# Pool engine's first-layer gather loop: zero fills of the expert hidden tiles between gather groups

A Trainium2 kernel in raw Bass, reviewed for correctness before it was run.

## The reference

~~~python
import numpy as np
import jax
import jax.numpy as jnp
def _softmax(x, axis=-1):
    return jax.nn.softmax(x, axis=axis)
def _gelu(x):
    return jax.nn.gelu(x, approximate=True)
def _silu(x):
    return jax.nn.silu(x)
def _sigmoid(x):
    return jax.nn.sigmoid(x)
def _layernorm(x, axis=-1, eps=1e-05):
    m = jnp.mean(x, axis=axis, keepdims=True)
    v = jnp.var(x, axis=axis, keepdims=True)
    return (x - m) / jnp.sqrt(v + eps)
def _scatter_add(tgt, idx, src, axis=0):
    return tgt.at[idx].add(src)
def _segment_sum(src, seg, n):
    return jax.ops.segment_sum(src, seg, n)
kernel_name = 'mk_gnn_ffn_d1_gnn_r8_e6029a'
def setup_inputs(seed: int=0):
    np.random.seed(seed)
    _w = jnp.asarray
    def _rec_inputs():
        import jax
        import jax.numpy as jnp
        _gk = jax.random.key(seed)
        x = -0.0003713 + 1 * jax.random.normal(jax.random.fold_in(_gk, 1), (12500, 256), jnp.float32)
        src = jax.random.randint(jax.random.fold_in(_gk, 2), (200000,), 0, 12500, jnp.int32)
        dst = jnp.minimum((12500 * jax.random.uniform(jax.random.fold_in(_gk, 3), (200000,)) ** 2.0).astype(jnp.int32), 99999)
        _o = jnp.argsort(dst, stable=True)
        src = src[_o]
        dst = dst[_o]
        edge_weight = jax.random.uniform(jax.random.fold_in(_gk, 12), (200000,), jnp.float32, 0.0, 0.999999)
        return (x, src, dst, edge_weight)
    x, src, dst, edge_weight = _rec_inputs()
    def _L0_gnn_setup():
        import jax, jax.numpy as jnp
        import numpy as np
        N_NODES = 6250
        N_EDGES = 200000
        F_IN = 256
        F_OUT = 256
        def _gcn_conv(x, src, dst, ew, W, b, n_nodes):
            xW = x @ W
            deg = jax.ops.segment_sum(ew, dst, num_segments=n_nodes) + 1.0
            dinv = jnp.where(deg > 0, jax.lax.rsqrt(deg), 0.0)
            norm = dinv[src] * ew * dinv[dst]
            agg = jax.ops.segment_sum(norm[:, None] * xW[src], dst, num_segments=n_nodes)
            agg = agg + (dinv * dinv)[:, None] * xW
            return agg + b
        key = jax.random.key(seed)
        ks = jax.random.split(key, 7)
        x = jax.random.normal(ks[0], (N_NODES, F_IN), dtype=jnp.float32)
        edge_index = jax.random.randint(ks[1], (2, N_EDGES), 0, N_NODES, dtype=jnp.int64)
        edge_weight = jax.random.uniform(ks[2], (N_EDGES,), dtype=jnp.float32)
        W1 = jax.random.normal(ks[3], (F_IN, F_OUT), dtype=jnp.float32) * (1.0 / np.sqrt(F_IN))
        b1 = jnp.zeros((F_OUT,), dtype=jnp.float32)
        W2 = jax.random.normal(ks[4], (F_OUT, F_OUT), dtype=jnp.float32) * (1.0 / np.sqrt(F_OUT))
        b2 = jnp.zeros((F_OUT,), dtype=jnp.float32)
        return {'x': x, 'edge_index': edge_index, 'edge_weight': edge_weight, 'W1': W1, 'b1': b1, 'W2': W2, 'b2': b2}
    _L0_gnn_all = _L0_gnn_setup()
    _L0_gnn_in = {k: v for k, v in _L0_gnn_all.items() if k in ('W1', 'b1', 'W2', 'b2')}
    del _L0_gnn_all
    def _L0_ffn_setup():
        import jax, jax.numpy as jnp
        import numpy as np
        NUM_EXPERTS = 8
        TOP_K = 2
        B, S, D = (8, 1024, 256)
        def _moe(tokens, router_w, w1, b1, w2, b2):
            N = tokens.shape[0]
            E = router_w.shape[0]
            logits = tokens.astype(jnp.float32) @ router_w.astype(jnp.float32).T
            probs = jax.nn.softmax(logits, axis=-1)
            rw, re = jax.lax.top_k(probs, TOP_K)
            if TOP_K > 1:
                rw = rw / jnp.maximum(rw.sum(-1, keepdims=True), 1e-12)
            rw = rw.astype(tokens.dtype)
            combine = jnp.zeros((N, E), tokens.dtype).at[jnp.arange(N)[:, None], re].set(rw)
            out = tokens
            for e in range(E):
                h = jax.nn.gelu(tokens @ w1[e] + b1[e], approximate=False)
                y = h @ w2[e] + b2[e]
                out = out + combine[:, e:e + 1] * y
            return out
        key = jax.random.key(seed)
        ks = jax.random.split(key, 4)
        scale = 1.0 / np.sqrt(D).astype(np.float32)
        return {'input_embeddings': jax.random.normal(ks[0], (B, S, D), jnp.float32), 'router_w': jax.random.normal(ks[1], (NUM_EXPERTS, D), jnp.float32) * scale, 'w1': jax.random.normal(ks[2], (NUM_EXPERTS, D, D), jnp.float32) * scale, 'b1': jnp.zeros((NUM_EXPERTS, D), jnp.float32), 'w2': jax.random.normal(ks[3], (NUM_EXPERTS, D, D), jnp.float32) * scale, 'b2': jnp.zeros((NUM_EXPERTS, D), jnp.float32)}
    _L0_ffn_all = _L0_ffn_setup()
    _L0_ffn_in = {k: v for k, v in _L0_ffn_all.items() if k in ('router_w', 'w1', 'b1', 'w2', 'b2')}
    del _L0_ffn_all
    return {'x': x, 'src': src, 'dst': dst, 'edge_weight': edge_weight, 'L0_gnn_W1': _L0_gnn_in['W1'], 'L0_gnn_b1': _L0_gnn_in['b1'], 'L0_gnn_W2': _L0_gnn_in['W2'], 'L0_gnn_b2': _L0_gnn_in['b2'], 'L0_ffn_router_w': _L0_ffn_in['router_w'], 'L0_ffn_w1': _L0_ffn_in['w1'], 'L0_ffn_b1': _L0_ffn_in['b1'], 'L0_ffn_w2': _L0_ffn_in['w2'], 'L0_ffn_b2': _L0_ffn_in['b2']}
def reference(x, src, dst, edge_weight, L0_gnn_W1, L0_gnn_b1, L0_gnn_W2, L0_gnn_b2, L0_ffn_router_w, L0_ffn_w1, L0_ffn_b1, L0_ffn_w2, L0_ffn_b2):
    import jax
    import jax.numpy as jnp
    def _L0_gnn_ref(x, edge_index, edge_weight, W1, b1, W2, b2):
        import jax, jax.numpy as jnp
        import numpy as np
        N_NODES = 6250
        N_EDGES = 200000
        F_IN = 256
        F_OUT = 256
        def _gcn_conv(x, src, dst, ew, W, b, n_nodes):
            xW = x @ W
            deg = jax.ops.segment_sum(ew, dst, num_segments=n_nodes) + 1.0
            dinv = jnp.where(deg > 0, jax.lax.rsqrt(deg), 0.0)
            norm = dinv[src] * ew * dinv[dst]
            agg = jax.ops.segment_sum(norm[:, None] * xW[src], dst, num_segments=n_nodes)
            agg = agg + (dinv * dinv)[:, None] * xW
            return agg + b
        src = edge_index[0]
        dst = edge_index[1]
        n = x.shape[0]
        h1 = jax.nn.relu(_gcn_conv(x, src, dst, edge_weight, W1, b1, n))
        h2 = jax.nn.relu(_gcn_conv(h1, src, dst, edge_weight, W2, b2, n))
        return h2
    def _L0_ffn_ref(input_embeddings, router_w, w1, b1, w2, b2):
        import jax, jax.numpy as jnp
        import numpy as np
        NUM_EXPERTS = 8
        TOP_K = 2
        B, S, D = (8, 1024, 256)
        def _moe(tokens, router_w, w1, b1, w2, b2):
            N = tokens.shape[0]
            E = router_w.shape[0]
            logits = tokens.astype(jnp.float32) @ router_w.astype(jnp.float32).T
            probs = jax.nn.softmax(logits, axis=-1)
            rw, re = jax.lax.top_k(probs, TOP_K)
            if TOP_K > 1:
                rw = rw / jnp.maximum(rw.sum(-1, keepdims=True), 1e-12)
            rw = rw.astype(tokens.dtype)
            combine = jnp.zeros((N, E), tokens.dtype).at[jnp.arange(N)[:, None], re].set(rw)
            out = tokens
            for e in range(E):
                h = jax.nn.gelu(tokens @ w1[e] + b1[e], approximate=False)
                y = h @ w2[e] + b2[e]
                out = out + combine[:, e:e + 1] * y
            return out
        b, s, d = input_embeddings.shape
        tokens = input_embeddings.reshape(b * s, d)
        return _moe(tokens, router_w, w1, b1, w2, b2).reshape(b, s, d)
    edge_index = jnp.stack([src, dst])
    x = x + _L0_gnn_ref(_layernorm(x, axis=-1), edge_index, edge_weight, L0_gnn_W1, L0_gnn_b1, L0_gnn_W2, L0_gnn_b2)
    x = x + _L0_ffn_ref(_layernorm(x, axis=-1)[None], L0_ffn_router_w, L0_ffn_w1, L0_ffn_b1, L0_ffn_w2, L0_ffn_b2)[0]
    return x
_drawn_inputs = setup_inputs
def setup_inputs(seed=0):
    import zlib
    import numpy as np
    out = dict(_drawn_inputs(seed))
    spreads = {'L0_gnn_b1': (0.0, 0.1),
     'L0_gnn_b2': (0.0, 0.1),
     'L0_ffn_b1': (0.0, 0.327),
     'L0_ffn_b2': (0.0, 0.1)}
    factors = {}
    for name, (base, spread) in spreads.items():
        noise = np.random.default_rng([zlib.crc32(name.encode()), seed]).standard_normal(out[name].shape)
        drawn = base * np.exp(spread * noise) if base else spread * noise
        out[name] = jnp.asarray(drawn.astype(out[name].dtype))
    for name, factor in factors.items():
        out[name] = (out[name] * factor).astype(out[name].dtype)
    return out
~~~

## The kernel before

This version passed the check below.

Parts that the change does not touch are left out, as marked.

~~~python
from contextlib import ExitStack
import concourse.bass as bass
from concourse import mybir
F32 = mybir.dt.float32
I32 = mybir.dt.int32
U32 = mybir.dt.uint32
ALU = mybir.AluOpType
ACT = mybir.ActivationFunctionType
AX = mybir.AxisListType
P = 128
N, D, NEDGE, NEXP = 12500, 256, 200000, 8
KD = D // P
NB = -(-N // P)
NP = NB * P
LAST = N - (NB - 1) * P
GE = 512
GT = GE // P
R = 4
MR = 5
NI = 98
NG = NI * R
NT = NG * GT
LO, HI = 16, 6
W = LO * HI
GQ = 98
GC = NG // GQ
FULLC = NEDGE // (GQ * GE)
REST = NEDGE - FULLC * GQ * GE
RESTQ, RESTE = REST // GE, REST % GE
PAD = P
DUMMY = PAD + NP
ACCW = DUMMY + P
DTOP, DNONE = NB + 1, NB
EPS = 1e-5
TINY = 1.2e-38
CH = 24
DT = 2
XS = 7
assert NG * GE >= NEDGE and FULLC == GC - 1 and R * GT == 16 and NI == NB == 2 * XS * (NI // (2 * XS))
def build(nc, x, src, dst, ew, gw1, gb1, gw2, gb2, rw, ew1, eb1, ew2, eb2, out):
    ctx = ExitStack()
    def sb(name, shape, dt=F32):
        return ctx.enter_context(nc.sbuf_tensor(name, shape, dt))
    def pb(name):
        return ctx.enter_context(nc.psum_tensor(name, [P, 512], F32))
    def sem(name):
        return ctx.enter_context(nc.semaphore(name))
    ytab = [nc.dram_tensor(f"ytab{l}", [NP + l * P, D], F32).ap() for l in range(2)]
    gtab = nc.dram_tensor("gtab", [3, NG], F32).ap()
    dtab = nc.dram_tensor("dtab", [2, P], F32).ap()
# ... lines 51 to 57 left out
    GW = GC * GE
# ... lines 59 to 84 left out
    TC = ACCW // LO
# ... lines 86 to 149 left out
    combT = sb("combT", [NEXP, P])
    hS = sb("hS", [P, 2, KD, P])
    part = [pb(f"part{i}") for i in range(2)]
    psG, psT = pb("psG"), pb("psT")
# ... lines 154 to 160 left out
    ps_tok, ps_lg, ps_comb = psT[:, 0:D], psT[:, D:D + NEXP], psT[0:NEXP, 384:512]
    held = {e: sem(f"held_{n}") for e, n in ((nc.vector, "dve"), (nc.scalar, "act"), (nc.tensor, "pe"), (nc.sync, "sp"), (nc.gpsimd, "pool"))}
    def hold(eng):
        eng.sem_inc(held[eng], 1)
# ... lines 165 to 199 left out
    s_y1out = [sem(f"s_y1out{i}") for i in range(XS)]
    s_msg = [sem(f"s_msg{r}") for r in range(MR)]
    s_sel = sem("s_sel")
    s_part = sem("s_part")
    s_added = sem("s_added")
    s_xfree = [sem(f"s_xfree{l}") for l in range(2)]
    s_xidx = [sem(f"s_xidx{l}") for l in range(2)]
    s_xmsg = [sem(f"s_xmsg{l}") for l in range(2)]
    s_xsel = [sem(f"s_xsel{l}") for l in range(2)]
    s_xpart = [sem(f"s_xpart{l}") for l in range(2)]
    s_xdone = [sem(f"s_xdone{l}") for l in range(2)]
    s_agg = [sem(f"s_agg{l}") for l in range(2)]
    s_lin = [sem(f"s_lin{l}") for l in range(2)]
    s_linD = [sem(f"s_linD{l}") for l in range(2)]
    s_y2 = sem("s_y2")
    s_y2T = sem("s_y2T")
    s_y2C = sem("s_y2C")
    s_y2out = sem("s_y2out")
    s_xl = [sem(f"s_xl{u}") for u in range(2)]
    s_x2 = sem("s_x2")
    s_ln = sem("s_ln")
    s_tok = sem("s_tok")
    s_tokT = sem("s_tokT")
    s_tokC = sem("s_tokC")
    s_front = sem("s_front")
    s_lg = sem("s_lg")
    s_lgD = sem("s_lgD")
    s_gap = sem("s_gap")
    s_th = sem("s_th")
    s_comb = sem("s_comb")
    s_combT = sem("s_combT")
    s_combC = sem("s_combC")
    s_b2 = sem("s_b2")
    s_bias = sem("s_bias")
    s_h = sem("s_h")
    s_gelu = sem("s_gelu")
    s_y = sem("s_y")
    s_yadd = sem("s_yadd")
    s_out = sem("s_out")
    block = ctx.enter_context(nc.Block())
    def words(eng, ap, n, low, high, why="they were worked out of node numbers below N, within these bounds"):
        _, v = nc.values_load_multi_w_load_instructions(ap, engines=[eng.engine], min_val=low, max_val=high,
                                                        skip_runtime_bounds_check_because=why)
        return v[0:n]
    def general(eng):
        return words(eng, tgeneral[0:1, 0:1], 1, 0, 1)[0]
    def bases_at(eng, at_row):
        return words(eng, tbase[0:1, bass.ds(at_row * R, R)], R, PAD - (W - LO), DUMMY - LO)
    C1, E1, C2, E2, ROW = range(5)
    def slot_word(eng, t, k):
        low, high = {C1: (PAD, DUMMY), E1: (0, NB + 1), C2: (PAD, DUMMY), E2: (0, NB + 1), ROW: (0, N - P)}[t]
        return words(eng, tslot[0:1, t, k - 1:k], 1, low, high)[0]
    class Slot:
        def __init__(self, k, u, pair=None, col=None, entry=None, row=None):
            self.k, self.u, self.pair = k, u, (k + u) // 2 if pair is None else pair
            self.col, self.entry, self.row = col, entry, row
    def late(eng, l, body):
        def places(n):
            if isinstance(n, int) and n == 0 and l == 1:
                return dict(col=PAD + N - P, entry=DTOP, row=N - P)
            c = n * -P + (NB - 1) * P
            return dict(col=c + PAD, entry=n * -1 + (NB - 1), row=c)
        for n in range(2):
            body(Slot(NI + 1 + n, (NI + 1 + n) % 2, **places(n)))
        with eng.Fori(1, NB // 2) as j:
            for u in range(2):
                body(Slot(j * 2 + (NI + 1 + u), (NI + 1 + u) % 2, pair=j + (NI // 2 + 1), **places(j * 2 + u)))
    def wait(eng, s, count):
        if not isinstance(count, int):
            eng.wait_ge(s, count)
        elif count > 0:
            eng.wait_ge(s, count)
    def stand(eng, slot):
        if not isinstance(slot.k, int):
            hold(eng)
    NTR = 4 * GC
    @block.sync
    def _(sp):
        sp.wait_ge(s_pads, 1)
        for dram, tile in ((dst, dst_i), (src, src_i), (ew, ew_g)):
            sp.dma_start(tile[:, 0:FULLC, :], dram[0:FULLC * GQ * GE].rearrange("(c q e) -> q c e", q=GQ, e=GE)).then_inc(s_edges, 16)
            tail = dram[FULLC * GQ * GE:FULLC * GQ * GE + RESTQ * GE]
            sp.dma_start(tile[0:RESTQ, FULLC, :], tail.rearrange("(q e) -> q e", e=GE)).then_inc(s_edges, 16)
            sp.dma_start(tile[RESTQ:RESTQ + 1, FULLC, 0:RESTE], dram[NEDGE - RESTE:NEDGE].rearrange("(a e) -> a e", a=1)).then_inc(s_edges, 16)
        sp.dma_start(ytab[1][NP:NP + P, :], xS[0][:, :]).then_inc(s_spare, 16)
        sp.wait_ge(s_gout, 3)
        with nc.allow_non_contiguous_dma(reason="784 words, once"):
            for n, t in enumerate((gmax, gbase, gextra)):
                sp.dma_start(gtab[n, :].rearrange("(c q) -> q c", q=GQ), t[:, :]).then_inc(s_grow, 16)
        sp.wait_ge(s_grow, 48)
        sp.dma_start(rows[:, :, :], gtab.rearrange("(o t) g -> o t g", o=1)).then_inc(s_gready, 16)
        def load_x(turn, j, k, n):
            sp.wait_ge(s_xused, (j + turn * (NB // XS)) * XS + k + 1)
            hold(sp)
            sp.dma_start(xin[0:n, k, :], x[bass.ds(j * (XS * P) + k * P, n), :]).then_inc(s_xin[k], 16)
        def store_y1(j, k):
            sp.wait_ge(s_y1, j * XS + k + 1)
            hold(sp)
            sp.dma_start(ytab[0][bass.ds(j * (XS * P) + k * P, P), :], y1[:, k, :]).then_inc(s_y1out[k], 16)
        with sp.Fori(0, NB // XS - 1) as j:
            for k in range(XS):
                load_x(0, j, k, P)
        for k in range(XS):
            load_x(0, NB // XS - 1, k, P if k < XS - 1 else LAST)
        for k in range(XS):
            load_x(1, 0, k, P)
        def turn(j, rows_of_last):
            for k in range(XS):
                store_y1(j - 1, k)
            for k in range(XS):
                sp.wait_ge(s_y1out[k], j * 16)
                hold(sp)
                load_x(1, j, k, P if k < XS - 1 else rows_of_last)
        with sp.Fori(1, NB // XS - 1) as j:
            turn(j, P)
        turn(NB // XS - 1, LAST)
        for k in range(XS):
            store_y1(NB // XS - 1, k)
        def further(l):
            with sp.Fori(0, NG) as g:
                sp.wait_ge(s_xfree[l], g + 1)
                hold(sp)
                sp.dma_start(xidx[:, :], srcT[:, bass.ds(g * GT, GT)]).then_inc(s_xidx[l], 16)
        def store_y2(s):
            sp.wait_ge(s_y2, s.k)
            wait(sp, s_y2out, s.k * 16 - 16)
            stand(sp, s)
            sp.dma_start(ytab[1][bass.ds(s.col - PAD, P), :], yS[s.u][:, :]).then_inc(s_y2out, 16)
        def load_x2(s):
            wait(sp, s_x2, s.k - 2)
            stand(sp, s)
            sp.dma_start(xS[s.u][:, :], x[bass.ds(s.row, P), :]).then_inc(s_xl[s.u], 16)
        def store_out(s):
            sp.wait_ge(s_yadd, s.k * NEXP)
            wait(sp, s_out, s.k * 16 - 16)
            stand(sp, s)
            sp.dma_start(out[bass.ds(s.row, P), :], res[s.u][:, :]).then_inc(s_out, 16)
        def both(s):
            load_x2(s)
            store_out(s)
        sp.wait_ge(s_tables, 1)
        for k in range(1, NI + 1):
            store_y2(Slot(k, k % 2, col=slot_word(sp, C1, k)))
        with sp.If(general(sp) > 0):
            further(0)
            late(sp, 0, store_y2)
            sp.wait_ge(s_y2out, (NI + NB) * 16)
            sp.wait_ge(s_y2C, NI + NB)
        sp.wait_ge(s_y2out, NI * 16)
        sp.wait_ge(s_y2C, NI)
        slots = {}
        for k in range(1, NI + 3):
            if k <= NI:
                slots[k] = Slot(k, k % 2, row=slot_word(sp, ROW, k))
                load_x2(slots[k])
            if k > 2:
                store_out(slots.pop(k - 2))
        with sp.If(general(sp) > 0):
            further(1)
            late(sp, 1, both)
            sp.wait_ge(s_out, (NI + NB) * 16)
        sp.wait_ge(s_out, NI * 16)
    @block.gpsimd
    def _(pool):
        pool.memset(ident[:, :], 0.0).then_inc(s_const, 1)
        pool.iota(iota[:, :], [[1, P]], base=0, channel_multiplier=0, allow_small_or_imprecise_dtypes=True).then_inc(s_const, 1)
        pool.wait_ge(s_const, 2)
        pool.affine_select(out=ident[:, :], in_=ident[:, :], compare_op=ALU.not_equal, fill=1.0, base=0,
                           pattern=[[-1, P]], channel_multiplier=1).then_inc(s_const, 1)
        pool.wait_ge(s_digits, 1)
        with pool.If(general(pool) > 0):
            with pool.Fori(0, NT // (2 * DT)) as j:
                for h in range(2):
                    pool.wait_ge(s_hieq, j * 2 + h + 1)
                    hold(pool)
                    pool.tensor_tensor(onehi[:, h, :, :], onehi[:, h, :, :],
                                       ewT[:, bass.ds((j * 2 + h) * DT, DT)].unsqueeze(2).broadcast_to([P, DT, NB]), ALU.mult)\
                        .then_inc(s_onehi, 1)
        with pool.Else():
            with pool.Fori(0, NI // 2) as j:
                for h in range(2):
                    pool.wait_ge(s_wheq, j * 2 + h + 1)
                    hold(pool)
                    pool.tensor_tensor(whi[:, h, :, :], whi[:, h, :, :],
                                       ewT[:, bass.ds((j * 2 + h) * R * GT, R * GT)].unsqueeze(2).broadcast_to([P, R * GT, HI]),
                                       ALU.mult).then_inc(s_whi, 1)
        for l in range(2):
            if l == 0:
                for k in range(XS):
                    pool.wait_ge(s_y1out[k], NB // XS * 16)
                pool.wait_ge(s_y1C, NB + XS)
            else:
                pool.wait_ge(s_y2out, NI * 16)
            for n in range(NG):
                q, g = l * NG + n, NG - 1 - n
                r = q % MR
                wait(pool, s_part, q - MR + 1)
                for j in range(GT):
                    pool.indirect_dma_start(msg[:, r * GT + j, :], None, ytab[l], bass.IndirectOffsetOnAxis(
                        ap=srcT[:, g * GT + j:g * GT + j + 1].bitcast(U32), axis=0)).then_inc(s_msg[r], 16)
            with pool.If(general(pool) > 0):
                pool.wait_ge(s_part, (l + 1) * NG)
                with pool.Fori(0, NG) as g:
                    pool.wait_ge(s_xidx[l], g * 16 + 16)
                    hold(pool)
                    for j in range(GT):
                        pool.indirect_dma_start(msg[:, j, :], None, ytab[l], bass.IndirectOffsetOnAxis(
                            ap=xidx[:, j:j + 1].bitcast(U32), axis=0)).then_inc(s_xmsg[l], 16)
                if l == 0:
                    pool.wait_ge(s_y2out, (NI + NB) * 16)
    @block.scalar
    def _(act):
        for l, (w, b) in enumerate(((gw1, gb1), (gw2, gb2))):
            act.dma_start(gw[l][:, :, :], w.rearrange("(k p) n -> p k n", p=P)).then_inc(s_wts, 16)
            act.dma_start(gb[l][:, :], b.rearrange("(o n) -> o n", o=1).broadcast_to([P, D])).then_inc(s_wts, 16)
        act.dma_start(rw_s, rw).then_inc(s_wts, 16)
        act.dma_start(b1_r, eb1.rearrange("e (k p) -> (e k) p", p=P)).then_inc(s_wts, 16)
        act.dma_start(b2_s[:, :], eb2).then_inc(s_wts, 16)
        act.dma_start(w1_s[:, :, :, :], ew1.rearrange("e (k p) n -> p e k n", p=P)).then_inc(s_wts, 16)
        act.dma_start(w2_s[:, :, :, :], ew2.rearrange("e (k p) n -> p e k n", p=P)).then_inc(s_wts, 16)
        for n in range(NTR):
            a, c = n // GC, n % GC
            tile = (dstT, relT, ewT, srcT)[a]
            act.wait_ge(s_edgeT, n + 1)
            act.activation(tile[:, c * GQ * GT:(c + 1) * GQ * GT].rearrange("p (q j) -> p j q", j=GT),
                           (psH[n % 2])[:, 0:GT * GQ].rearrange("p (j q) -> p j q", j=GT), ACT.Copy).then_inc(s_edgeC, 1)
        act.wait_ge(s_rwt, 1)
        act.activation(rwT[:, :, :].rearrange("p k e -> p (k e)"), psG[:, 0:KD * NEXP], ACT.Copy).then_inc(s_rwt, 1)
        act.activation(b1_s[:, :, :].rearrange("p e k -> p (e k)"), psG[:, 32:32 + NEXP * KD], ACT.Copy).then_inc(s_rwt, 1)
        act.wait_ge(s_var, 2)
        act.activation(dinv[:, 0:NB], dinv[:, 0:NB], ACT.Sqrt).then_inc(s_std, 1)
        act.activation(lnscale, lnscale, ACT.Sqrt).then_inc(s_std, 1)
        act.preload_act_table(ACT.Gelu)
        act.wait_ge(s_dinv, 1)
        with nc.allow_non_contiguous_dma(reason="256 words, once"):
            act.dma_start(dtab.rearrange("b p -> p b"), dinv[:, NB - 2:NB]).then_inc(s_dtab, 16)
        act.wait_ge(s_dtab, 16)
        top_rows = dtab.rearrange("b p -> (b p)")[LAST:LAST + P].rearrange("(p o) -> p o", o=1)
        act.dma_start(dinv[:, DTOP:DTOP + 1], top_rows).then_inc(s_dtab, 16)
        with act.Fori(0, NB // XS) as j:
            for k in range(XS):
                act.wait_ge(s_y1T, j * XS + k + 1)
                hold(act)
                act.activation(accT[:, :, bass.ds(j * (XS * P) + k * P + PAD, P)],
                               y1banks[k][:, 0:D].rearrange("p (k n) -> p k n", k=KD), ACT.Copy).then_inc(s_y1C, 1)
        def sums(l, s):
            wait(act, s_lin[l], s.k - 1)
            if l == 0:
                wait(act, s_y2C, s.k - 1)
            stand(act, s)
            act.activation(aggS[:, :, :], accT[:, :, bass.ds(s.col, P)], ACT.Copy).then_inc(s_agg[l], 1)
        def back(s):
            act.wait_ge(s_y2T, s.k)
            stand(act, s)
            act.activation(accT[:, :, bass.ds(s.col, P)], ps_tok.rearrange("p (k n) -> p k n", k=KD), ACT.Copy).then_inc(s_y2C, 1)
        def token(s):
            act.wait_ge(s_tokT, s.k)
            wait(act, s_h, (s.k - 2) * NEXP)
            wait(act, s_lg, s.k - 2)
            stand(act, s)
            act.activation(tokS[s.u][:, :, :], ps_tok.rearrange("p (k n) -> p k n", k=KD), ACT.Copy).then_inc(s_tokC, 1)
        def tanh(s):
            act.wait_ge(s_gap, s.k)
            wait(act, s_comb, s.k - 1)
            stand(act, s)
            act.activation(th[:, :], gap[:, :], ACT.Tanh, scale=0.5).then_inc(s_th, 1)
        def weightsT(s):
            act.wait_ge(s_combT, s.k)
            wait(act, s_b2, s.k - 1)
            stand(act, s)
            act.activation(combT[:, :], ps_comb, ACT.Copy).then_inc(s_combC, 1)
        def gelu(s, e):
            act.wait_ge(s_h, (s.k - 1) * NEXP + e + 1)
            wait(act, s_y, (s.k - 1) * NEXP + e - 1)
            stand(act, s)
            for m in range(KD):
                g = act.activation(hS[:, e % 2, m, :], psH[e % 2][:, m * P:(m + 1) * P], ACT.Gelu, bias=b1_s[:, e, m:m + 1])
            g.then_inc(s_gelu, 1)
        def late0(s):
            sums(0, s)
            back(s)
        def late1(s):
            sums(1, s)
            token(s)
            tanh(s)
            weightsT(s)
            for e in range(NEXP):
                gelu(s, e)
        act.wait_ge(s_tables, 1)
        for k in range(1, NI + 1):
            s = Slot(k, k % 2, col=slot_word(act, C1, k))
            act.wait_ge(s_added, k * R)
            sums(0, s)
            back(s)
        with act.If(general(act) > 0):
            act.wait_ge(s_xdone[0], 1)
            late(act, 0, late0)
        last = None
        for k in range(1, NI + 2):
            s = Slot(k, k % 2, col=slot_word(act, C2, k)) if k <= NI else None
            if last:
                gelu(last, 0)
                gelu(last, 1)
            if s:
                act.wait_ge(s_added, NG + k * R)
                sums(1, s)
            if last:
                weightsT(last)
                for e in range(2, NEXP - 1):
                    gelu(last, e)
            if s:
                token(s)
            if last:
                gelu(last, NEXP - 1)
            if s:
                tanh(s)
            last = s
        with act.If(general(act) > 0):
            act.wait_ge(s_xdone[1], 1)
            late(act, 1, late1)
    @block.tensor
    def _(pe):
        pe.sem_inc(s_degmm, 2)
        pe.wait_ge(s_const, 3)
        pe.wait_ge(s_chain, 6 + GC)
        for n in range(NTR):
            a, c = n // GC, n % GC
            tile = (dst_f, rel_g, ew_g, src_f)[a]
            if n >= 2:
                pe.wait_ge(s_edgeC, n - 1)
            for j in range(GT):
                t = pe.transpose(psH[n % 2][:, j * GQ:(j + 1) * GQ], tile[:, c, j * P:(j + 1) * P], ident[0:GQ, 0:GQ])
            t.then_inc(s_edgeT, 1)
        pe.wait_ge(s_wts, 9 * 16)
        for k in range(KD):
            pe.transpose(psG[:, k * NEXP:(k + 1) * NEXP], rw_s[:, k * P:(k + 1) * P], ident[0:NEXP, 0:NEXP])
        pe.transpose(psG[:, 32:32 + NEXP * KD], b1_r, ident[0:NEXP * KD, 0:NEXP * KD]).then_inc(s_rwt, 1)
        def deg_step(j, h, first, last):
            pe.wait_ge(s_onelo, j * 2 + h + 1)
            pe.wait_ge(s_onehi, j * 2 + h + 1)
            for k in range(DT):
                m = pe.matmul(psT[0:NB, 0:P], onehi[:, h, k, :], onelo[:, h, k, :], start=first and k == 0,
                              stop=last and k == DT - 1, skip_group_check=True)
            m.then_inc(s_degmm, 1)
        pe.wait_ge(s_digits, 1)
        with pe.If(general(pe) > 0):
            for h in range(2):
                deg_step(0, h, h == 0, False)
            with pe.Fori(1, NT // (2 * DT) - 1) as j:
                for h in range(2):
                    deg_step(j, h, False, False)
            for h in range(2):
                deg_step(NT // (2 * DT) - 1, h, False, h == 1)
        with pe.Else():
            with pe.Fori(0, NI // 2) as j:
                for h in range(2):
                    pe.wait_ge(s_wlo, j * 2 + h + 1)
                    pe.wait_ge(s_whi, j * 2 + h + 1)
                    hold(pe)
                    for r in range(R):
                        for k in range(GT):
                            m = pe.matmul(part[h][0:LO, r * HI:(r + 1) * HI], wlo[:, h, r * GT + k, :], whi[:, h, r * GT + k, :],
                                          start=(k == 0), stop=(k == GT - 1))
                    m.then_inc(s_wmm, 1)
            pe.wait_ge(s_wsum, 1)
            for k in range(P // LO):
                t = pe.transpose(psT[0:NB, k * LO:(k + 1) * LO], degw[:, 0, PAD // LO + k:DUMMY // LO:P // LO], ident[0:LO, 0:LO])
            t.then_inc(s_wsum, 1)
        pe.wait_ge(s_degT, 1)
        pe.transpose(psT[:, 128:128 + NB], degT, ident[0:NB, 0:NB]).then_inc(s_degT, 1)
        with pe.Fori(0, NB // XS) as j:
            for k in range(XS):
                pe.wait_ge(s_y1, j * XS + k + 1)
                pe.wait_ge(s_y1C, j * XS + k + 1)
                hold(pe)
                for m in range(KD):
                    t = pe.transpose(y1banks[k][:, m * P:(m + 1) * P], y1[:, k, m * P:(m + 1) * P], ident[:, :])
                t.then_inc(s_y1T, 1)
        pe.wait_ge(s_y1C, NB + XS)
        def sums(l, s, biases_behind=1):
            pe.wait_ge(s_agg[l], s.k)
            wait(pe, s_linD[l], s.k - 1)
            if l == 1:
                wait(pe, s_bias, s.k - biases_behind)
            stand(pe, s)
            for k in range(KD):
                m = pe.matmul(ps_lin, aggS[:, k, :], gw[l][:, k, :], start=(k == 0), stop=(k == KD - 1))
            m.then_inc(s_lin[l], 1)
        def turn_y2(s):
            pe.wait_ge(s_y2, s.k)
            wait(pe, s_y2C, s.k - 1)
            stand(pe, s)
            for k in range(KD):
                t = pe.transpose(psT[:, k * P:(k + 1) * P], yS[s.u][:, k * P:(k + 1) * P], ident[:, :])
            t.then_inc(s_y2T, 1)
        def turn_tok(s):
            pe.wait_ge(s_tok, s.k)
            wait(pe, s_tokC, s.k - 1)
            wait(pe, s_combC, s.k - 1)
            stand(pe, s)
            for k in range(KD):
# ... lines 601 to 631 left out
        def project(s, e):
# ... lines 633 to 635 left out
            for m in range(KD):
                mm = pe.matmul(psY[e % 2][:, 0:D], hS[:, e % 2, m, :], w2_s[:, e, m, :], start=(m == 0), stop=(m == KD - 1))
            mm.then_inc(s_y, 1)
        def products(slot, tile0, sel0):
# ... lines 640 to 644 left out
        def group(l, n):
            q, r = l * NG + n, n % R
            m = q % MR
            if l == 0 and n % 2 == 0:
                pe.wait_ge(s_msg[(q + 1) % MR], ((q + 1) // MR + 1) * (16 * GT))
            pe.wait_ge(s_msg[m], (q // MR + 1) * (16 * GT))
# ... lines 651 to 744 left out
    def _(v):
# ... lines 746 to 1060 left out
        for i in range(NI):
            s = Slot(i, i % 2, entry=slot_word(v, E1, i)) if i else None
            bases = bases_at(v, NI - 1 - i)
            for r in range(R):
                q = i * R + r
                add(q, bases[R - 1 - r])
                if q + R < NG:
                    selection(q + R)
                if s and r == 1:
                    linear(0, s)
                    table2(s)
# ... lines 1072 to 1137 left out
_INS = ["x", "src", "dst", "edge_weight", "L0_gnn_W1", "L0_gnn_b1", "L0_gnn_W2", "L0_gnn_b2",
        "L0_ffn_router_w", "L0_ffn_w1", "L0_ffn_b1", "L0_ffn_w2", "L0_ffn_b2"]
def kernel(**inputs):
# ... lines 1141 to 1145 left out
    for name in _INS:
        a = np.ascontiguousarray(inputs[name])
        arrays[f"in_{name}"] = a
        args.append(nc.dram_tensor(f"in_{name}", a.shape, mybir.dt.from_np(a.dtype), kind="ExternalInput").ap())
    out = nc.dram_tensor("out", [N, D], F32, kind="ExternalOutput").ap()
# ... lines 1151 to 1154 left out
~~~

## The change

While Pool issues the indirect gathers of the first graph layer, it also clears both halves of `hS` after every second group. The hidden tiles are idle throughout that layer, so the fills go into Pool time between descriptor batches and need no new buffer. The grouping by two matches the tensor engine, which takes first-layer groups in pairs. The second layer's gather and the expert stage stay as they were.

~~~diff
--- before.py
+++ after.py
@@ -396,8 +396,11 @@
                 wait(pool, s_part, q - MR + 1)
                 for j in range(GT):
                     pool.indirect_dma_start(msg[:, r * GT + j, :], None, ytab[l], bass.IndirectOffsetOnAxis(
                         ap=srcT[:, g * GT + j:g * GT + j + 1].bitcast(U32), axis=0)).then_inc(s_msg[r], 16)
+                if l == 0 and n % 2 == 1:
+                    for u in range(2):
+                        pool.memset(hS[:, u, :, :], 0.0)
             with pool.If(general(pool) > 0):
                 pool.wait_ge(s_part, (l + 1) * NG)
                 with pool.Fori(0, NG) as g:
                     pool.wait_ge(s_xidx[l], g * 16 + 16)
~~~

## The check

The check is the build for the chip, then a run in the instruction-level simulator with its race detector on. The run must end, and the outputs must be finite and agree with the reference within bounds. The ways it can end:

A. it passes
B. a data race: two accesses to the same memory (SBUF, PSUM or DRAM) that nothing orders, a PSUM bank conflict among them
C. a semaphore race: a wait that different increments can meet, or an increment or clear that is not ordered with a wait and can change what the wait sees
D. deadlock or hang: instructions wait on each other for ever, whether the build finds the cycle, the simulator stops, or the run times out
E. NaN or inf turns up in an output or on the way
F. wrong values: finite, but they differ from the reference by more than the check allows
G. a read of memory that was never written or still holds another tile's data, or an access out of bounds
H. the build refuses the kernel: no space, an operand or instruction that the hardware rules do not allow, or a check of the builder such as low-precision accumulation
I. the chip stops the program with an error

## The review, before the run

**What is added.** NG = 392, and `n % 2 == 1` holds 196 times, so layer 0 gains 392 Pool memsets. Each covers `hS[:, u, :, :]`, which is [128, 2, 128] fp32 in SBUF. The shape, dtype and engine are legal. The definition `sb("hS", [P, 2, KD, P])` fits the indices u = 0, 1. No PSUM is touched.

**Who else uses hS.** ACT writes it in `gelu` (`act.activation(hS[:, e % 2, m, :], ...)`). PE reads it in `project` (`pe.matmul(psY[e % 2][:, 0:D], hS[:, e % 2, m, :], ...)`). Both run only in the second-layer phase. No layer-0 reader appears in the code shown, and no alias of `hS` is visible. Each gelu rewrites both m halves before PE reads them, so the zeros never reach an output in a normal run. F and E look closed.

**Semaphore counts.** The memsets carry no `then_inc` and the change adds no wait. `s_msg[r]` still receives 16·GT per group, `s_part` is unchanged, and the ring wait `wait(pool, s_part, q - MR + 1)` keeps its numbers. PE's paired wait on `s_msg[(q + 1) % MR]` needs one group beyond the current one. The ring has MR = 5 slots, so Pool can still run ahead. No deadlock and no semaphore race come from this.

**Ordering of memset against gelu (least trust).** The last fills come at n = 391 of layer 0. ACT's first write to `hS` follows this chain:
- Pool's layer-1 gathers increment `s_msg`.
- PE's products lead to `s_part`, and the vector engine's adds lead to `s_added`.
- ACT's `sums(1, s)` leads to `s_agg`, then PE, and on through the token path to `s_h`.
- `act.wait_ge(s_h, (s.k - 1) * NEXP + e + 1)` then admits the gelu.

Every link is a semaphore except the first. What must be shown is that the memset has completed, and the memset signals nothing. The only thing tying it to the chain is that Pool's later `indirect_dma_start` calls stand behind it in program order.

The DMA's increment reports the landing of the gathered rows. It says nothing of an earlier Pool write to another buffer. The Trainium skill's GPSIMD Engine Reference says that consecutive Pool instructions are no barrier between the eight cores, and that completion reaches only those who wait on the instruction's own semaphore. Descriptor generation uses a pair of cores, while a 128-partition memset uses all eight.

After layer 0, Pool runs no compute instruction with an increment that could stand for the earlier ones. Only waits, a branch and DMAs follow in the ordinary path. `pool.wait_ge(s_y2out, NI * 16)` waits for SP's stores, which do not depend on the memsets.

The rest of the kernel treats completion as something to be waited for, even on one engine. Pool runs `pool.wait_ge(s_const, 2)` between its own memset of `ident` and `affine_select`. ACT waits on its own `s_y2C` before it reads `accT` again. A checker strict enough to need those waits has no edge from these memsets to the gelu writes or to PE's reads.

**Memset against memset.** The fill at n = 3 overwrites the fill at n = 1 with no wait between them. The engine and partitions are the same, so each core writes its own bytes in order. This is probably accepted, though it is a second possible report.

**Time.** On a real run the last fill ends long before the first gelu, so the values would be right. The risk lies in the ordering proof and not in the numbers. The kernel passes only if the detector lets a Pool-issued DMA inherit the completion of earlier Pool compute.

**Checked safe.** The gathers' `msg` and `srcT` are untouched. The `general(pool)` branch is unchanged. The fill adds a write and no new read.

Chances: A 0.36, B 0.57, C 0.02, D 0.01, E 0.01, F 0.01, G 0.01, H 0.01, I 0.00.

Forecast: B.

## The result

The version failed with a data race.

~~~text
RaceCondition: Single-core race (core 0)
WRITE(hS) without proper synchronization with prior op WRITE(hS) which is Pool instruction #115, but this WRITE is only synchronized with Pool instructions through #106.
Prior Instruction I-3102 :  PL Memset out=[dt.float32@hS_set:[[512, 128], [1, 256]]] mode=Const constant=0 
Current Instruction I-3128 :  PL Memset out=[dt.float32@hS_set:[[512, 128], [1, 256]]] mode=Const constant=0 
~~~

## The repair

A later version passed the same check. Against the failing version:

~~~diff
--- before.py
+++ after.py
@@ -230,18 +230,19 @@
     s_combT = sem("s_combT")
     s_combC = sem("s_combC")
     s_b2 = sem("s_b2")
     s_bias = sem("s_bias")
     s_h = sem("s_h")
     s_gelu = sem("s_gelu")
     s_y = sem("s_y")
     s_yadd = sem("s_yadd")
     s_out = sem("s_out")
+    s_rest = sem("s_rest")
     block = ctx.enter_context(nc.Block())
     def words(eng, ap, n, low, high, why="they were worked out of node numbers below N, within these bounds"):
         _, v = nc.values_load_multi_w_load_instructions(ap, engines=[eng.engine], min_val=low, max_val=high,
                                                         skip_runtime_bounds_check_because=why)
         return v[0:n]
     def general(eng):
         return words(eng, tgeneral[0:1, 0:1], 1, 0, 1)[0]
     def bases_at(eng, at_row):
         return words(eng, tbase[0:1, bass.ds(at_row * R, R)], R, PAD - (W - LO), DUMMY - LO)
@@ -393,19 +394,20 @@
             for n in range(NG):
                 q, g = l * NG + n, NG - 1 - n
                 r = q % MR
                 wait(pool, s_part, q - MR + 1)
                 for j in range(GT):
                     pool.indirect_dma_start(msg[:, r * GT + j, :], None, ytab[l], bass.IndirectOffsetOnAxis(
                         ap=srcT[:, g * GT + j:g * GT + j + 1].bitcast(U32), axis=0)).then_inc(s_msg[r], 16)
                 if l == 0 and n % 2 == 1:
                     for u in range(2):
-                        pool.memset(hS[:, u, :, :], 0.0)
+                        wait(pool, s_rest, n // 2 * 2 + u)
+                        pool.memset(hS[:, u, :, :], 0.0).then_inc(s_rest, 1)
             with pool.If(general(pool) > 0):
                 pool.wait_ge(s_part, (l + 1) * NG)
                 with pool.Fori(0, NG) as g:
                     pool.wait_ge(s_xidx[l], g * 16 + 16)
                     hold(pool)
                     for j in range(GT):
                         pool.indirect_dma_start(msg[:, j, :], None, ytab[l], bass.IndirectOffsetOnAxis(
                             ap=xidx[:, j:j + 1].bitcast(U32), axis=0)).then_inc(s_xmsg[l], 16)
                 if l == 0:
@@ -491,18 +493,19 @@
         act.wait_ge(s_tables, 1)
         for k in range(1, NI + 1):
             s = Slot(k, k % 2, col=slot_word(act, C1, k))
             act.wait_ge(s_added, k * R)
             sums(0, s)
             back(s)
         with act.If(general(act) > 0):
             act.wait_ge(s_xdone[0], 1)
             late(act, 0, late0)
+        act.wait_ge(s_rest, NG // 2 * 2)
         last = None
         for k in range(1, NI + 2):
             s = Slot(k, k % 2, col=slot_word(act, C2, k)) if k <= NI else None
             if last:
                 gelu(last, 0)
                 gelu(last, 1)
             if s:
                 act.wait_ge(s_added, NG + k * R)
                 sums(1, s)
~~~

## Which parts matter

Each of these was run through the same check:

- only the part of the repair at lines 239 to 239 (from `block = ctx.enter_context(nc.Block())`) of the failing version: failed with a data race, as before
- the repair without its part at lines 402 to 402 (from `pool.memset(hS[:, u, :, :], 0.0)`) of the failing version: failed with a data race, as before
- the repair without its part at lines 500 to 500 (from `last = None`) of the failing version: failed with a data race, as before

## Why

**The fault.** The added line `pool.memset(hS[:, u, :, :], 0.0)` carries no `.then_inc`. No semaphore wait on any engine can therefore be met by a fill's completion. The same bytes of `hS` are written again two groups later, and by ACT's gelu in the second layer.

**The reported pair.** Both instructions in the message are Pool memsets of `hS` with the same printed pattern, `[[512, 128], [1, 256]]`. Within one trip the two fills touch different halves, since u is 0 and then 1. Two fills meet only across trips of the same u.

The first such meeting is n = 1 against n = 3. In layer 0, q equals n and MR is 5, so `wait(pool, s_part, q - MR + 1)` asks for −1 at n = 3. The helper `wait` emits nothing for a count that is not positive. The first real `s_part` wait comes at q = 5. Between these two fills Pool issues only gathers and the other half's fill, and waits for nothing.

**The numbers.** The message says the current write is synchronized with Pool only through #106, while the prior write is #115. GT is 512 / 128 = 4, so groups n = 0 and n = 1 issue 8 gathers. If each gather counts as one Pool instruction, the fill with u = 0 at n = 1 is the ninth after whatever precedes the gathers. The two ids in the message lie 26 apart, where this count gives 10 from that fill to its next trip, so a gather may take more than one id. 106 + 9 = 115 fits that fill, if #106 is the last counted Pool instruction before the loop. The message prints no trip, so this is a fit and not a proof.

Program order on Pool did not count as completion. The kernel already shows the pattern required: `pool.wait_ge(s_const, 2)` stands between Pool's own memset of `ident` and its `affine_select`.

**The repair.** `.then_inc(s_rest, 1)` gives each fill a completion signal. The line `wait(pool, s_rest, n // 2 * 2 + u)` asks for 0 and 1 at n = 1, for 2 and 3 at n = 3, and for 390 and 391 at n = 391. Each fill thus waits for every earlier one, which removes the printed pair.

The last fill brings `s_rest` to 392, and no Pool wait covers it. `act.wait_ge(s_rest, NG // 2 * 2)` asks for 196 · 2 = 392 before ACT's second-layer loop. Every gelu then follows every fill. PE's reads of `hS` presumably follow the gelus through `s_gelu`; the lines of `project` that would hold that wait are not printed.

**What the runs of parts decide.** The declaration of `s_rest` alone still races. Without the Pool lines it still races. Without ACT's wait it still races, so chaining the fills on Pool is not enough. The chain from Pool's later gathers through PE and the vector engine to the gelu does not stand in for the fill's own completion. Both halves of the repair are needed. It is a cure, because real completion waits now order the accesses.

**Not settled.** The messages of the partial runs are not printed. By count, the access left open without ACT's wait is at least the last fill against later users of `hS`, but the exact pair is not shown. The Pool wait and the Pool increment were removed together, so no run separates them. Dropping the fills gives back the kernel before, which passed. Clearing `hS` once would remove the repeated writes but would still leave a fill for ACT to be ordered behind; not run.

## On a chip

For the reported pair probably no harm: both fills write zeros, and the Trainium skill's "GPSIMD Engine Reference" gives each core its own 16 partitions and lets it start an instruction after its share of the one before. A fill landing between a gelu and PE's read of its output would corrupt expert values; no semaphore excludes it, but a long run of gathers and engine work lies between. This rests on that page and the code; nothing shown measures it.

## The review in hindsight

The letter was right. The deciding step was that "the memset signals nothing", together with the comparison to `pool.wait_ge(s_const, 2)`. The doubt about ACT was also sound, since the run without ACT's wait still raced.

The real flaw is the ranking. The pair the tool reported was put second and judged likely to pass: "The engine and partitions are the same, so each core writes its own bytes in order. This is probably accepted, though it is a second possible report." That leaned on the detector crediting program order on one engine, against the `s_const` wait the review itself quoted in the paragraph before. Evaluating `q - MR + 1` at n = 3 gives −1, so no wait at all stands between the fills of n = 1 and n = 3, as the review itself said.

The sentence "The kernel passes only if the detector lets a Pool-issued DMA inherit the completion of earlier Pool compute" holds as a necessary condition, but a pass also needed the detector to accept the two memsets, so 0.36 for A was too generous.

## What to carry to other kernels

When an instruction that writes a buffer is added inside a loop, check it first against its own next trip, and only then against other engines. The runs here show that, for the check, program order on Pool did not order two memsets of the same bytes; the run without ACT's wait indicates that increments on later gathers did not vouch for an earlier memset either. For a compute write by Pool, ACT or the vector engine, check that the write is covered by an increment (its own, or one on a later compute instruction of its engine) or by an explicit drain, that the next write to those bytes stands behind a wait for that increment, or behind the drain, and behind any reader in between, and that every later user on another engine is ordered behind a wait for the count that covers it.
